# A change to a kernel

A Trainium2 kernel in raw Bass. Each change is traced through the code before it is run; then its result is given, and at the end why.

## The inputs

From the reference program:

~~~python
kernel_name = 'mk_flamingo_gated_d2_seqx_r4_9b6004'
~~~

The reference program's inputs, by name, type and shape:

~~~text
x: float32 [8, 256, 512]
ctx_2048: float32 [8, 256, 512]
g_xattn: float32 [2]
g_ffn: float32 [2]
L0_xattn_q_w: float32 [512, 512]
L0_xattn_q_b: float32 [512]
L0_xattn_k_w: float32 [512, 512]
L0_xattn_k_b: float32 [512]
L0_xattn_v_w: float32 [512, 512]
L0_xattn_v_b: float32 [512]
L0_xattn_k_img_w: float32 [512, 512]
L0_xattn_k_img_b: float32 [512]
L0_xattn_v_img_w: float32 [512, 512]
L0_xattn_v_img_b: float32 [512]
L0_xattn_o_w: float32 [512, 512]
L0_xattn_o_b: float32 [512]
L0_xattn_norm_q_w: float32 [512]
L0_xattn_norm_k_w: float32 [512]
L0_xattn_norm_k_img_w: float32 [512]
L0_ffn_w_gate: float32 [2048, 512]
L0_ffn_w_up: float32 [2048, 512]
L0_ffn_w_down: float32 [512, 2048]
L0_ffn_ln_weight: float32 [2048]
L1_xattn_Wq: float32 [512, 2048]
L1_xattn_Wk: float32 [512, 2048]
L1_xattn_Wv: float32 [512, 2048]
L1_xattn_Wo: float32 [2048, 512]
L1_ffn_ln1_w: float32 [512]
L1_ffn_ln2_w: float32 [512]
L1_ffn_kv_d_w: float32 [512, 128]
L1_ffn_q_d_w: float32 [512, 128]
L1_ffn_k_u_w: float32 [128, 256]
L1_ffn_v_u_w: float32 [128, 512]
L1_ffn_q_u_w: float32 [128, 256]
L1_ffn_rope_k_w: float32 [512, 256]
L1_ffn_rope_q_w: float32 [128, 256]
L1_ffn_o_w: float32 [512, 512]
L1_ffn_sh_gate: float32 [512, 256]
L1_ffn_sh_up: float32 [512, 256]
L1_ffn_sh_down: float32 [256, 512]
L1_ffn_r_gate: float32 [7, 512, 256]
L1_ffn_r_up: float32 [7, 512, 256]
L1_ffn_r_down: float32 [7, 256, 512]
L1_ffn_router_w: float32 [512, 7]
L1_ffn_router_b: float32 [7]
~~~

## The kernel

This version passes the check below. Parts that the changes do not touch are left out, as marked.

~~~python
from contextlib import ExitStack
import numpy as np
import concourse.bass as bass
from concourse import mybir
ALU = mybir.AluOpType
ACT = mybir.ActivationFunctionType
AX = mybir.AxisListType
F32 = mybir.dt.float32
F32R = mybir.dt.float32r
BF16 = mybir.dt.bfloat16
I32 = mybir.dt.int32
U32 = mybir.dt.uint32
P = 128
BATCH, SEQ, D = 8, 256, 512
TOK = BATCH * SEQ
TILES = TOK // P
TB = SEQ // P
C = D // P
NH = 16
ROUND = 12582912.0
# ... lines 21 to 30 left out
def wait_apart(eng, sem, value, begun):
    eng.wait_ge(sem, value)
    eng.wait_ge(begun, 1)
class Chain:
    def __init__(self, eng, sem, begun):
        self.eng, self.sem, self.begun, self.base, self.n = eng, sem, begun, 0, 0
    def turn(self, base):
        self.base, self.n = base, 0
    def step(self, ins):
        ins.then_inc(self.sem, 1)
        self.n += 1
    def wait(self):
        self.eng.wait_ge(self.sem, self.base + self.n)
def inverse_sqrt(dve, chain, out, var, tmp):
    chain.step(dve.tensor_scalar(out.bitcast(I32), var.bitcast(I32), -0.5, 1597463007.0, ALU.mult, ALU.add))
    for _ in range(3):
        chain.wait()
        chain.step(dve.tensor_tensor(tmp, out, out, ALU.mult))
        chain.wait()
        chain.step(dve.scalar_tensor_tensor(tmp, tmp, -0.5, var, ALU.mult, ALU.mult))
        chain.wait()
        chain.step(dve.scalar_tensor_tensor(out, tmp, 1.5, out, ALU.add, ALU.mult))
INVERSE_SQRT_STEPS = 10
class Norm:
    def __init__(self, nc, tag, x, begun, place, stats=None):
        self.x, self.begun, self.given = x, begun, stats is not None
        self.agg, self.var, self.rstd, self.tmp = (
            place(nc.sbuf_tensor(f"{tag}_ln_{n}", [P, TILES, *shape], F32))
            for n, shape in (("agg", (2,)), ("var", ()), ("rstd", ()), ("tmp", ())))
        self.stats = stats if self.given else place(nc.sbuf_tensor(f"{tag}_ln_stats", [P, TILES, 6], F32))
        self.stats_done, self.steps = nc.alloc_semaphore(f"{tag}_ln_stats_done"), nc.alloc_semaphore(f"{tag}_ln_steps")
    def find_spread(self, dve, chain, first, end):
        part = slice(first, end)
        if not self.given:
            with dve.Fori(first, end) as n:
                dve.bn_stats(self.stats[:, bass.ds(n, 1), :].rearrange("p o n -> p (o n)"), tile_of(self.x, n)).then_inc(self.stats_done, 1)
            dve.wait_ge(self.stats_done, end)
        for n in range(first, end):
            ins = dve.bn_aggr(self.agg[:, n, :], self.stats[:, n, :])
        chain.step(ins)
        chain.wait()
        chain.step(dve.tensor_scalar(self.var[:, part], self.agg[:, part, 1], LN_EPS, None, ALU.add))
        chain.wait()
        inverse_sqrt(dve, chain, self.rstd[:, part], self.var[:, part], self.tmp[:, part])
        chain.wait()
    def normalised(self, dve, out, n):
        return dve.tensor_scalar(out, tile_of(self.x, n), self.agg[:, bass.ds(n, 1), 0:1].rearrange("p o e -> p (o e)"),
                                 self.rstd[:, bass.ds(n, 1)], ALU.subtract, ALU.mult)
class Picks:
    def __init__(self, nc, ctx):
        def sb(name, shape, dt=F32):
            return ctx.enter_context(nc.sbuf_tensor(f"picks_{name}", shape, dt, side="right"))
# ... lines 83 to 92 stand in the diff
    return x[:, bass.ds(n, 1), :].rearrange("p o n -> p (o n)")
def chunks(bank):
    return bank.rearrange("p (c q) -> p c q", c=C)
class Attention:
    def __init__(self, nc, ctx, tag, begun, ident, units, scale, turned_buffers, causal=False):
        self.begun, self.ident, self.units, self.scale, self.buffers = begun, ident[:, :], units, scale, turned_buffers
        self.groups = units // TB
        self.causal = causal
        def sb(name, shape, dt=F32):
            return ctx.enter_context(nc.sbuf_tensor(f"{tag}_{name}", shape, dt))
        self.prob = sb("prob", [P, 2, 4, SEQ])
        self.prob_t = sb("prob_t", [P, turned_buffers, TB, 4, SEQ])
        self.peak, self.neg_peak, self.mass, self.inv_mass = (sb(n, [P, 2, 4]) for n in ("peak", "neg_peak", "mass", "inv_mass"))
        self.s_ps = ctx.enter_context(nc.psum_tensor(f"{tag}_s_ps", [P, 4, SEQ], F32))
        self.t_ps = ctx.enter_context(nc.psum_tensor(f"{tag}_t_ps", [P, TB, 512], F32))
        self.o_ps = ctx.enter_context(nc.psum_tensor(f"{tag}_o_ps", [P, 2, 512], F32))
        def sem(name):
            return nc.alloc_semaphore(f"{tag}_{name}")
        self.s_ready, self.peak_found, self.peak_done, self.exp_done = sem("s_ready"), sem("peak_found"), sem("peak_done"), sem("exp_done")
        self.mass_inverted, self.prob_done, self.t_ready = sem("mass_inverted"), sem("prob_done"), sem("t_ready")
        self.turned0, self.turned1 = sem("turned0"), sem("turned1")
        self.o_ready, self.o_hi_done, self.o_lo_done = sem("o_ready"), sem("o_hi_done"), sem("o_lo_done")
# ... lines 115 to 129 left out
    def find_peak(self, dve, b, u, scale=None):
        n, w = b * self.units + u, self.keys(u)
        for half in range(2):
# ... lines 133 to 135 left out
            dve.tensor_reduce(peak, self.s_ps[:, js, 0:w], AX.X, ALU.max).then_inc(self.peak_found, 1)
            dve.wait_ge(self.peak_found, 2 * n + (half + 1))
            if scale is None:
                ins = dve.tensor_scalar(neg_peak, peak, -self.scale, None, ALU.mult)
            else:
                ins = dve.tensor_scalar(neg_peak, peak, scale, -1.0, ALU.mult, ALU.mult)
            ins.then_inc(self.peak_done, 1)
    def exponentials(self, act, b, u, scale=None):
        n, w = b * self.units + u, self.keys(u)
        act.wait_ge(self.t_ready, at(b, TB * self.units, TB * (u - 1)))
        for j in range(4):
            if j % 2 == 0:
                act.wait_ge(self.peak_done, 2 * n + (j // 2 + 1))
            ins = act.activation(self.prob[:, u % 2, j, 0:w], self.s_ps[:, j, 0:w], ACT.Exp, bias=self.neg_peak[:, u % 2, j:j + 1],
                                 scale=self.scale if scale is None else scale, accum_out=self.mass[:, u % 2, j:j + 1])
            if j % 2 == 1:
                ins.then_inc(self.exp_done, 1)
    def invert_mass(self, dve, b, u):
        n = b * self.units + u
        for half in range(2):
            js = slice(2 * half, 2 * half + 2)
            dve.wait_ge(self.exp_done, 2 * n + (half + 1))
            dve.reciprocal(self.inv_mass[:, u % 2, js], self.mass[:, u % 2, js]).then_inc(self.mass_inverted, 1)
# ... lines 159 to 202 left out
    def output_low(self, dve, b, g, to, high, of):
        dve.wait_ge(self.o_hi_done, b * self.groups + g + 1)
        dve.tensor_tensor(to, of, f32(high), ALU.subtract).then_inc(self.o_lo_done, 1)
def image_attention(nc, x_res, ident, begun, x_dram, ctx_t, w_t, rows, gate, handed, picks):
# ... lines 207 to 209 left out
    QB, KB, VB, OB, NQ, NK = range(6)
# ... lines 211 to 218 left out
    with ExitStack() as ctx:
        def sb(name, shape, dt=F32):
            return ctx.enter_context(nc.sbuf_tensor(f"{tag}_{name}", shape, dt))
        def sem(name):
            return nc.alloc_semaphore(f"{tag}_{name}")
# ... lines 224 to 230 left out
        gate_sb, gain = sb("gate_sb", [P, 1]), sb("gain", [P, 1])
        ctx_f = sb("ctx_f", [P, C, SEQ])
        ctx_hi, ctx_lo = sb("ctx_hi", [P, C, SEQ], F32R), sb("ctx_lo", [P, C, SEQ], F32R)
        xt_hi, xt_lo = sb("xt_hi", [P, C, SEQ], F32R), sb("xt_lo", [P, C, SEQ], F32R)
        xn, qf, kf = sb("xn", [P, TB, D]), sb("qf", [P, TB, D]), sb("kf", [P, TB, D])
        qt_hi, qt_lo = sb("qt_hi", [P, C, SEQ], F32R), sb("qt_lo", [P, C, SEQ], F32R)
# ... lines 237 to 243 stand in the diff
        eps = sb("eps", [P, TB])
        neg_peak = sb("neg_peak", [P, TB, P])
        peak_t = sb("peak_t", [P, SEQ], F32R)
        pick_f = early_raw[:, 0, 0:2, :].rearrange("p a (b n) -> p (a b) n", b=2)
        stats, agg = sb("stats", [P, TB, 6]), sb("agg", [P, TB, 2])
# ... lines 249 to 252 left out
        raw_v = early_raw[:, :, :, :].rearrange("p a j s -> p (a j s)").rearrange("p (c n) -> p c n", c=C)
        raw = prob[:, :, :, :, :].rearrange("p a j t s -> p a (j t s)").rearrange("p a (c n) -> p a c n", c=C)
        s_ps = ctx.enter_context(nc.psum_tensor(f"{tag}_s_ps", [P, 4, TB, SEQ], F32))
# ... lines 256 to 264 left out
        row_done, gain_done, eps_done = sem("row_done"), sem("gain_done"), sem("eps_done")
# ... lines 266 to 268 left out
        xn_done, xt_hi_done, k_hat_done, q_hat_done = sem("xn_done"), sem("xt_hi_done"), sem("k_hat_done"), sem("q_hat_done")
        kt_hi_done, qt_hi_done, k_squared, q_squared = sem("kt_hi_done"), sem("qt_hi_done"), sem("k_squared"), sem("q_squared")
        s_ready, peak_done, st_ready, exp_done = sem("s_ready"), sem("peak_done"), sem("st_ready"), sem("exp_done")
        mass_half, w_ready = sem("mass_half"), sem("w_ready")
# ... lines 273 to 278 stand in the diff
        TURNS = range(-2, BATCH)
        FIRST_PLACES = (("q0", 1), ("q1", 1), ("v0", 1), ("v1", 1))
        PLACES = (("mt", 0), ("xt0", 1), ("v0", 1), ("xt1", 1), ("mean", -1), ("q0", 1), ("q1", 1), ("m0", 0), ("v1", 1), ("kt0", 1),
                  ("kt1", 1), ("n0", 0), ("qt0", 1), ("qt1", 1), ("m1", 0), ("k0", 2), ("n1", 0), ("k1", 2), ("o0", 0), ("o1", 0))
        use_of = {("xt0", 0): 0, ("xt1", 0): 1}
# ... lines 284 to 308 left out
        def await_ready(eng, name, s):
            eng.wait_ge(ring_ready, use_of[name, s] + 1)
# ... lines 311 to 313 left out
        def _(sp):
# ... lines 315 to 322 left out
            sp.dma_start(gate_sb[:, :], gate).then_inc(gate_in, 16)
# ... lines 324 to 331 left out
            def load_piece(k):
# ... lines 333 to 339 left out
                sp.dma_start(piece(k), handed.w_dram[n // PER_WEIGHT][:, cols]).then_inc(piece_in[r], 16)
# ... lines 341 to 375 left out
        def _(pool):
            def context_low(s):
# ... lines 378 to 380 left out
                pool.tensor_tensor(ctx_lo[:, :, :], ctx_f[:, :, :], f32(ctx_hi[:, :, :]), ALU.subtract).then_inc(ctx_lo_done, 1)
            def add_row(s):
                pool.wait_ge(xn_done, TB * s + TB)
                for t in range(TB):
                    ins = pool.tensor_tensor(x_res[:, s * TB + t, :], x_res[:, s * TB + t, :], row[:, OB, :], ALU.add)
                ins.then_inc(row_added, 1)
            def output_low(i, h):
                pool.wait_ge(o_hi_done, 2 * i + h + 1)
                pool.tensor_tensor(o_lo[:, 2 * h:2 * h + 2, :], o_f[:, :, :], f32(o_hi[:, 2 * h:2 * h + 2, :]),
                                   ALU.subtract).then_inc(o_lo_done, 1)
# ... lines 391 to 393 left out
            pool.memset(shifts[:, 1:2], -ROUND).then_inc(consts_done, 1)
# ... lines 395 to 405 left out
            for r in range(2):
# ... lines 407 to 410 left out
                ins = pool.memset(share[:, r, 1 - r:2 - r], 0.0)
            ins.then_inc(spread_done, 1)
            context_low(0)
            pool.wait_ge(w_hi_done[WV], 1)
            pool.tensor_tensor(w_lo[WV][:, :, :], raw_v, f32(w_hi[WV][:, :, :]), ALU.subtract).then_inc(w_lo_done[WV], 1)
# ... lines 416 to 624 left out
        def _(act):
# ... lines 626 to 684 left out
            def next_weights(i, place):
                for k in steps_of(i, place):
# ... lines 687 to 692 left out
                    else:
# ... lines 694 to 697 left out
                        act.activation(of, of, ACT.Identity, bias=shifts[:, 0:1], scale=inv_mean[:, w:w + 1]).then_inc(shifted, 1)
                        act.wait_ge(shifted, n + 1)
                        act.activation(of.bitcast(BF16)[:, 0:PIECE], of, ACT.Sign, bias=shifts[:, 1:2]).then_inc(rounded, 1)
# ... lines 701 to 710 left out
            act.activation(gain[:, :], gate_sb[:, :], ACT.Tanh).then_inc(gain_done, 1)
            for i in TURNS:
# ... lines 713 to 753 left out
                if now:
                    output_raw(i, 1)
                next_weights(i, 3)
# ... lines 757 to 765 stand in the diff
            def find_spread(s):
                kx_chain.turn((CHAIN + 2) * s)
                if here(s):
                    kx_chain.step(spread(s))
            def spread(s):
                dve.wait_ge(x_in[s - 4] if s >= 4 else (x_in0, x_in1, x_rest)[min(s, 2)], 16)
                for t in range(TB):
                    dve.bn_stats(stats[:, t, :], x_res[:, s * TB + t, :]).then_inc(stats_done, 1)
                dve.wait_ge(stats_done, TB * s + TB)
                for t in range(TB):
                    ins = dve.bn_aggr(agg[:, t, :], stats[:, t, :])
                return ins
            def normalise(s):
                if s > 0:
                    await_ready(dve, "xt1", s - 1)
                for t in range(TB):
                    dve.tensor_scalar(xn[:, t, :], x_res[:, s * TB + t, :], agg[:, t, 0:1], kx_rstd[:, TB + t:TB + t + 1],
                                      ALU.subtract, ALU.mult).then_inc(xn_done, 1)
            def key_scales(s):
                if here(s + 1):
                    kx_chain.wait()
                    dve.tensor_scalar(kx_var[:, TB:], agg[:, :, 1], LN_EPS, None, ALU.add)
                if s >= 0:
                    dve.wait_ge(k_squared, TB * s + TB)
                    ins = dve.scalar_tensor_tensor(kx_var[:, 0:TB], k_sum[:, :], 1.0 / D, eps[:, :], ALU.mult, ALU.add)
                else:
                    ins = dve.memset(kx_var[:, 0:TB], 1.0)
                kx_chain.step(ins)
                kx_chain.wait()
                inverse_sqrt(dve, kx_chain, kx_rstd[:, :], kx_var[:, :], kx_tmp[:, :])
                kx_chain.wait()
# ... lines 797 to 800 left out
            def query_scales(s):
                dve.wait_ge(q_squared, TB * s + TB)
                q_chain.turn(CHAIN * s + s)
                q_chain.step(dve.scalar_tensor_tensor(q_var[:, :], q_sum[:, :], 1.0 / D, eps[:, :], ALU.mult, ALU.add))
                q_chain.wait()
                inverse_sqrt(dve, q_chain, q_rstd[:, :], q_var[:, :], q_tmp[:, :])
                q_chain.wait()
# ... lines 808 to 819 left out
            def low(name, s, t, to, high, done):
                dve.wait_ge(done, TB * s + t + 1)
                cols = slice(t * P, (t + 1) * P)
                dve.tensor_tensor(to[:, :, cols], chunks(bank_of(f"{name}{t}", s)), f32(high[:, :, cols]),
                                  ALU.subtract).then_inc(free_of(f"{name}{t}", s), 1)
            def find_peak(s, c):
# ... lines 826 to 828 left out
                dve.tensor_reduce(neg_peak[:, :, c::HD].rearrange("p t j -> p j t"), s_ps[:, :, :, :], AX.X, ALU.max,
                                  negate=True).then_inc(peak_done, 1)
            def invert(i, h):
# ... lines 832 to 834 left out
                dve.reciprocal(inv_mass[:, :], bank_of(f"m{h}", i)[:, 0:SEQ]).then_inc(free_of(f"m{h}", i), 1)
# ... lines 836 to 840 left out
            def add_to_x(i, t):
                await_ready(dve, f"o{t}", i)
                dve.wait_ge(row_added, i + 1)
                x = x_res[:, i * TB + t, :]
                dve.scalar_tensor_tensor(x, bank_of(f"o{t}", i), gain[:, 0:1], x, ALU.mult, ALU.add).then_inc(free_of(f"o{t}", i), 1)
            def find_spread_after(i):
# ... lines 847 to 852 stand in the diff
                                  ALU.add).then_inc(free_of("mean", 0), 1)
                await_free(dve, "mean", 0)
                dve.tensor_scalar(handed.w_mean[:, :], total[:, :], 1.0 / (D * 2048), 1e-5, ALU.mult, ALU.max).then_inc(mean_steps, 2)
                dve.wait_ge(mean_steps, 2)
                dve.reciprocal(inv_mean[:, :], handed.w_mean[:, :]).then_inc(mean_steps, 1)
            dve.wait_ge(eps_done, 1)
            find_spread(0)
# ... lines 860 to 868 left out
            for i in TURNS:
                now, nxt, after = here(i), here(i + 1), here(i + 2)
                if i == -1:
                    dve.wait_ge(row_done, 1)
                if i >= 0 and nxt:
# ... lines 874 to 879 stand in the diff
                if i == 1:
                    mean_magnitudes()
                if nxt:
                    find_spread(i + 2)
# ... lines 884 to 892 left out
                if i == -1:
                    value(i + 1, 0)
                    dve.wait_ge(gain_done, 1)
                    dve.tensor_scalar(row[:, OB, :], row[:, OB, :], gain[:, 0:1], None, ALU.mult).then_inc(row_done, 1)
# ... lines 897 to 932 left out
def quantised_ffn(nc, x_res, ident, begun, handed, ln_row, gate, cross, cross_w):
# ... lines 934 to 937 left out
    with ExitStack() as ctx:
        def sb(name, shape, dt=F32):
            return ctx.enter_context(nc.sbuf_tensor(f"b_{name}", shape, dt))
# ... lines 941 to 952 stand in the diff
        junk = sb("junk", [P, 512], BF16)
        x_peak, x_scale = sb("x_peak", [P, TB]), sb("x_scale", [P, TB])
        up_scale, gate_scale = sb("up_scale", [P, 2, TB]), sb("gate_scale", [P, 2, TB])
# ... lines 956 to 963 left out
        d_ps = ctx.enter_context(nc.psum_tensor("b_d_ps", [P, 512], F32))
        gate_in, lnw_in, gain_done, ident_done = sem("gate_in"), sem("lnw_in"), sem("gain_done"), sem("ident_done")
        cross_in, cross_hi_done, cross_stats = sem("cross_in"), sem("cross_hi_done"), sem("cross_stats")
        steps, spread_found, centred, xn_done, spread_x, xq_done, xt_ready, xqt_done = (
            sem(n) for n in ("steps", "spread_found", "centred", "xn_done", "spread_x", "xq_done", "xt_ready", "xqt_done"))
        g_ready, u_ready, sg_done, h_done, hw_done, squared = (sem(n) for n in ("g_ready", "u_ready", "sg_done", "h_done", "hw_done", "squared"))
        spread_h, hq_done, ht_ready, ht_copied, d_ready, x_done, scales_done, down_done = (
            sem(n) for n in ("spread_h", "hq_done", "ht_ready", "ht_copied", "d_ready", "x_done", "scales_done", "down_done"))
# ... lines 972 to 980 left out
        def _(sp):
            sp.dma_start(gate_sb[:, :], gate).then_inc(gate_in, 16)
# ... lines 983 to 987 left out
        def _(pool):
            def weight(n, k):
                pool.wait_ge(h_done, n * NB + k + 1)
                if k == 0 and n >= 2:
                    pool.wait_ge(hq_done, n - 1)
# ... lines 993 to 999 stand in the diff
                for t in range(TB):
                    n = j * TB + t
                    pool.wait_ge(centred, n - 1)
                    pool.tensor_tensor(xn[:, t, :], xc[:, t, :], norm_of.rstd[:, n:n + 1].to_broadcast([P, D]), ALU.mult).then_inc(xn_done, 1)
# ... lines 1004 to 1011 left out
                    normalise((n + 3) // 2)
            pool.wait_ge(cross_hi_done, 1)
            pool.tensor_tensor(cross.wq_lo[:, :, :], cross.raw[:, 0], f32(cross.wq_hi[:, :, :]), ALU.subtract)
# ... lines 1015 to 1022 stand in the diff
                mm.then_inc(xt_ready, 1)
            def up(n, k):
                if k == 0:
                    pe.wait_ge(xqt_done, n // 2 + 1)
                m = n * NB + k
                for ps, w, free, ready in ((g_ps, w_gate, sg_done, g_ready), (u_ps, w_up, h_done, u_ready)):
                    if m >= 2:
                        pe.wait_ge(free, m - 1)
                    for c in range(C):
                        mm = pe.matmul(ps[:, k % 2, :], xqt[:, n // 2 % 2, c, n % 2, :], w[:, c, quarter(k)], start=c == 0, stop=c == C - 1)
# ... lines 1033 to 1058 left out
                    up(n, 2)
                    up(n, 3)
                if tile(n - 2):
                    down(n - 2)
# ... lines 1063 to 1069 stand in the diff
                act.wait_ge(xt_ready, j + 1)
                if j >= 2:
                    act.wait_ge(u_ready, 2 * (j - 1) * NB)
                act.activation(xqt[:, j % 2], xt_ps[:, :, :, :], ACT.Copy).then_inc(xqt_done, 1)
            def silu(n, k):
                m = n * NB + k
                if k == 0:
                    act.wait_ge(scales_done, n // 2 + 1)
# ... lines 1078 to 1080 left out
                act.activation(sg[:, k % 2, :], g_ps[:, k % 2, :], ACT.Silu, scale=gate_scale[:, n // 2 % 2, n % 2:n % 2 + 1]).then_inc(sg_done, 1)
# ... lines 1082 to 1087 left out
            def round_h(n):
# ... lines 1089 to 1091 left out
                act.activation(hq[:, n % 2, :], hw[:, n % 2, :], ACT.Copy, bias=-ROUND).then_inc(hq_done, 1)
            def copy_h(n, half):
                act.wait_ge(ht_ready, 2 * n + half + 1)
                if half == 0 and n > 0:
                    act.wait_ge(d_ready, n)
# ... lines 1097 to 1104 stand in the diff
                    silu(n, 1)
                    square(n, 0)
                if tile(n - 2):
                    copy_h(n - 2, 0)
# ... lines 1109 to 1119 left out
                if n % 2 == 0 and tile(n + 2):
                    round_x((n + 2) // 2)
                if n == TILES:
                    act.wait_ge(cross_in, 32)
                    act.activation(cross.wq_hi[:, :, :], cross.raw[:, 0], ACT.Copy).then_inc(cross_hi_done, 1)
        @block.vector
# ... lines 1126 to 1132 stand in the diff
                chain.wait()
                chain.step(dve.reciprocal(x_scale[:, :], x_peak[:, :]))
                dve.tensor_scalar(up_scale[:, j % 2, :], x_peak[:, :], w_mean[:, 1:2], None, ALU.mult)
                dve.tensor_scalar(gate_scale[:, j % 2, :], x_peak[:, :], w_mean[:, 0:1], None, ALU.mult).then_inc(scales_done, 1)
            def spread_x_out(j):
                chain.wait()
                for t in range(TB):
                    dve.tensor_scalar(xn[:, t, :], xn[:, t, :], x_scale[:, t:t + 1], ROUND, ALU.mult, ALU.add).then_inc(spread_x, 1)
            def gated(n, k):
                m = n * NB + k
                if k == 0:
                    dve.wait_ge(scales_done, n // 2 + 1)
# ... lines 1145 to 1149 left out
                dve.scalar_tensor_tensor(h[:, n % 2, quarter(k)], u_ps[:, k % 2, :], up_scale[:, n // 2 % 2, n % 2:n % 2 + 1], sg[:, k % 2, :],
                                         ALU.mult, ALU.mult).then_inc(h_done, 1)
            def find_peak(n, half):
                dve.wait_ge(hw_done, n * NB + 2 * half + 2)
                chain.step(dve.tensor_reduce(h_peak[:, n % 2, half:half + 1], hw[:, n % 2, half * F // 2:(half + 1) * F // 2], AX.X, ALU.max,
                                             apply_absolute_value=True))
            def invert_deviation(n):
                one = slice(n % 2, n % 2 + 1)
                rstd, tmp, half = h_rstd[:, one], h_tmp[:, one], h_half[:, one]
                dve.wait_ge(squared, n * NB + NB)
                chain.step(dve.tensor_reduce(sq_all[:, one], sq_sum[:, n % 2, :], AX.X, ALU.add))
                chain.wait()
                dve.tensor_reduce(h_all[:, one], h_peak[:, n % 2, :], AX.X, ALU.max)
                chain.step(dve.tensor_scalar(h_var[:, one], sq_all[:, one], 1.0 / F, RMS_EPS, ALU.mult, ALU.add))
                chain.wait()
                dve.tensor_scalar(half, h_var[:, one], -0.5, None, ALU.mult)
                chain.step(dve.tensor_scalar(rstd.bitcast(I32), h_var[:, one].bitcast(I32), -0.5, 1597463007.0, ALU.mult, ALU.add))
                for _ in range(3):
                    chain.wait()
                    chain.step(dve.scalar_tensor_tensor(tmp, rstd, half, rstd, ALU.mult, ALU.mult))
                    chain.wait()
                    chain.step(dve.scalar_tensor_tensor(rstd, tmp, 1.5, rstd, ALU.add, ALU.mult))
            def find_scales(n):
                one = slice(n % 2, n % 2 + 1)
                chain.wait()
                chain.step(dve.tensor_scalar(h_all[:, one], h_all[:, one], h_rstd[:, one], 1e-5, ALU.mult, ALU.max))
                chain.wait()
                chain.step(dve.reciprocal(h_scale[:, one], h_all[:, one]))
                dve.tensor_scalar(down_scale[:, n % 4:n % 4 + 1], h_all[:, one], down_gain[:, 0:1], None, ALU.mult).then_inc(down_done, 1)
                chain.wait()
                chain.step(dve.tensor_scalar(h_scale[:, one], h_scale[:, one], h_rstd[:, one], 127.0, ALU.mult, ALU.mult))
            def spread_out(n):
                chain.wait()
                dve.tensor_scalar(hw[:, n % 2, :], hw[:, n % 2, :], h_scale[:, n % 2:n % 2 + 1], ROUND, ALU.mult, ALU.add).then_inc(spread_h, 1)
            def add_to_x(n):
                dve.wait_ge(d_ready, n + 1)
                dve.wait_ge(down_done, n + 1)
# ... lines 1187 to 1200 stand in the diff
                if tile(n - 1):
                    find_scales(n - 1)
                if tile(n):
# ... lines 1204 to 1208 left out
                if n % 2 == 0 and tile(n + 2):
                    find_x_scales((n + 2) // 2)
                if tile(n):
                    gated(n, 2)
                if n % 2 == 0 and tile(n + 2):
                    spread_x_out((n + 2) // 2)
# ... lines 1215 to 1222 left out
                if n == TILES + 1:
                    dve.wait_ge(cross_stats, 2 * TB)
                    cross.find_spread(dve, chain, 0, 2 * TB)
                    cross.normalise(dve, x_res, 0)
LATENT_PARTS = (2 * C * P, 3 * (D // 2) + D)
class CrossHanded:
    def __init__(self, nc, ctx):
        def sb(name, shape, dt=F32):
            return ctx.enter_context(nc.sbuf_tensor(f"bc_{name}", shape, dt, side="right"))
        lat, up = LATENT_PARTS
        words = 2 * C * D + TB * D
        sb("early", [P, words])
        base = self.base = nc.sbuf_top
        def place(name, shape, dt, word):
            return nc.alloc_sbuf_tensor_at(f"bc_{name}", shape, dt, offset=base + 4 * word)
        self.raw, self.xn = place("raw", [P, 2, C, D], F32, 0), place("xn", [P, TB, D], F32, 2 * C * D)
        latent = place("latent", [P, 2 * lat + 2 * up], F32R, 0)
        self.latent_hi, self.latent_lo = [latent[:, 0:lat], latent[:, 2 * lat:2 * lat + up]], [latent[:, lat:2 * lat], latent[:, 2 * lat + up:]]
        self.ln = place("ln", [P, D], F32, words - D)
        self.wq_hi, self.wq_lo = sb("wq_hi", [P, C, D], F32R), sb("wq_lo", [P, C, D], F32R)
        self.late_hi, self.late_lo = (w[:, :, :].rearrange("p c n -> p (c n)") for w in (self.wq_hi, self.wq_lo))
        self.xt_hi, self.xt_lo = sb("xt_hi", [P, C, SEQ], F32R), sb("xt_lo", [P, C, SEQ], F32R)
        self.lat_hi, self.lat_lo = sb("lat_hi", [P, 2, SEQ], F32R), sb("lat_lo", [P, 2, SEQ], F32R)
        self.row_var, self.row_rstd, self.row_tmp = (sb(n, [P, 2, TILES]) for n in ("row_var", "row_rstd", "row_tmp"))
        self.shift, self.ratio = sb("shift", [P, TILES]), sb("ratio", [P, TILES])
        self.stats, self.agg = sb("stats", [P, TILES, 6]), sb("agg", [P, TILES, 2])
        self.var, self.rstd, self.tmp = (sb(n, [P, TILES]) for n in ("var", "rstd", "tmp"))
    def tile_stats(self, dve, x_res, n):
        return dve.bn_stats(self.stats[:, n, :], x_res[:, n, :])
    def find_spread(self, dve, chain, first, end):
        part = slice(first, end)
        for n in range(first, end):
            ins = dve.bn_aggr(self.agg[:, n, :], self.stats[:, n, :])
        chain.step(ins)
        chain.wait()
        chain.step(dve.tensor_scalar(self.var[:, part], self.agg[:, part, 1], LN_EPS, None, ALU.add))
        chain.wait()
        inverse_sqrt(dve, chain, self.rstd[:, part], self.var[:, part], self.tmp[:, part])
        chain.wait()
    def find_row_scales(self, dve, chain, first, end):
        part = slice(first, end)
        for n in range(first, end):
            ins = dve.bn_aggr(self.agg[:, n, :], self.stats[:, n, :])
        chain.step(ins)
        chain.wait()
        dve.tensor_scalar(self.row_var[:, 0, part], self.agg[:, part, 1], LN_EPS, None, ALU.add)
        chain.step(dve.tensor_scalar(self.row_var[:, 1, part], self.agg[:, part, 1], 1.0 + LN_EPS, LN_EPS * LN_EPS, ALU.mult, ALU.add))
        chain.wait()
        rstd = self.row_rstd[:, :, part]
        inverse_sqrt(dve, chain, rstd, self.row_var[:, :, part], self.row_tmp[:, :, part])
        chain.wait()
        dve.scalar_tensor_tensor(self.shift[:, part], self.agg[:, part, 0], -1.0, rstd[:, 0, :], ALU.mult, ALU.mult)
        chain.step(dve.tensor_tensor(self.ratio[:, part], rstd[:, 0, :], rstd[:, 1, :], ALU.mult))
        chain.wait()
        return dve.tensor_tensor(self.ratio[:, part], self.ratio[:, part], self.row_var[:, 0, part], ALU.mult)
    def normalise(self, dve, x_res, s):
        for t in range(TB):
            n = s * TB + t
            ins = dve.tensor_scalar(self.xn[:, t, :], x_res[:, n, :], self.agg[:, n, 0:1], self.rstd[:, n:n + 1], ALU.subtract, ALU.mult)
        return ins
def cross_attention(nc, x_res, ident, begun, handed, xnt_dram, ctx_t, w_t, gate, latent_w, latent_ln):
# ... lines 1284 to 1291 left out
    with ExitStack() as ctx:
        def sb(name, shape, dt=F32):
            return ctx.enter_context(nc.sbuf_tensor(f"c_{name}", shape, dt))
        def sem(name):
            return nc.alloc_semaphore(f"c_{name}")
        raw, xn = handed.raw, handed.xn
        w_hi = [handed.wq_hi] + [sb(f"w_hi{n}", [P, C, D], F32R) for n in (WK, WV, WO)]
        w_lo = [handed.wq_lo] + [sb(f"w_lo{n}", [P, C, D], F32R) for n in (WK, WV, WO)]
        gate_sb, gain = sb("gate_sb", [P, 1]), sb("gain", [P, 1])
# ... lines 1301 to 1312 left out
        gate_in, gain_done, w_in, w_hi_done, w_lo_done = sem("gate_in"), sem("gain_done"), [sem("w_in0"), sem("w_in1")], sem("w_hi_done"), sem("w_lo_done")
        xt_in, ctx_in, xt_hi_done, xt_lo_done, stored = (sem(n) for n in ("xt_in", "ctx_in", "xt_hi_done", "xt_lo_done", "stored"))
        ctx_hi_done, ctx_lo_done, ring_ready, ring_free = sem("ctx_hi_done"), sem("ctx_lo_done"), sem("ring_ready"), [sem("ring_free0"), sem("ring_free1")]
        xn_done, stats_done, chain_steps = sem("xn_done"), sem("stats_done"), sem("chain_steps")
        latent_in, ln_in, rope_in, latent_hi_done, latent_lo_done, rope_hi_done = (
            sem(n) for n in ("latent_in", "ln_in", "rope_in", "latent_hi_done", "latent_lo_done", "rope_hi_done"))
        scales_done, rows_done, scaled, turned_hi_done, lat_hi_done = (
            sem(n) for n in ("scales_done", "rows_done", "scaled", "turned_hi_done", "lat_hi_done"))
# ... lines 1321 to 1336 left out
        def await_ready(eng, name, s):
            eng.wait_ge(ring_ready, use_of[name, s] + 1)
# ... lines 1339 to 1344 left out
        def _(sp):
# ... lines 1346 to 1350 left out
            def store_turned(s):
                await_free(sp, "xt0", s)
                await_free(sp, "xt1", s)
# ... lines 1354 to 1620 left out
        def _(dve):
# ... lines 1622 to 1648 left out
            for s in TURNS:
# ... lines 1650 to 1713 left out
                if s == LATENT + 5:
                    dve.wait_ge(ln_in, 16)
                    for t in range(TB):
                        dve.wait_ge(rows_done, t + 1)
                        ins = dve.scalar_tensor_tensor(rows[:, t, :], rows[:, t, :], handed.ratio[:, t:t + 1], handed.ln[:, :], ALU.mult, ALU.mult)
# ... lines 1719 to 1726 left out
class ExpertHanded:
    def __init__(self, nc, ctx, late_base, expert_words):
        def sb(name, shape, dt=F32):
            return ctx.enter_context(nc.sbuf_tensor(f"el_{name}", shape, dt))
        self.router = sb("router", [P, C, 8])
        self.ln = sb("ln", [P, D])
        self.var, self.rstd, self.tmp = (sb(n, [P, TILES]) for n in ("var", "rstd", "tmp"))
        self.gate, self.bias, self.gain = sb("gate", [P, 8]), sb("bias", [P, 8]), sb("gain", [P, 8])
        base = nc.sbuf_base + 4 * TB * D
        self.w_hi = nc.alloc_sbuf_tensor_at("el_w_hi", [P, expert_words], F32R, offset=base)
        self.raw = nc.alloc_sbuf_tensor_at("el_raw", [P, expert_words], F32, offset=base + 4 * expert_words)
        self.w_lo = nc.alloc_sbuf_tensor_at("el_w_lo", [P, expert_words], F32R, offset=late_base)
        self.r = nc.alloc_sbuf_tensor_at("el_r", [P, 2, TB, D], F32, offset=late_base + 4 * expert_words)
# ... lines 1740 to 1745 left out
    def normalise(self, dve, h_res, b):
        for t in range(TB):
            n = b * TB + t
            ins = dve.scalar_tensor_tensor(self.r[:, b % 2, t, :], h_res[:, n, :], self.rstd[:, n:n + 1], self.ln[:, :], ALU.mult, ALU.mult)
        return ins
def latent_attention(nc, x_res, h_res, h_sq, ident, begun, handed, picks, w_dram, rope_dram, late, expert_dram, expert_rows):
# ... lines 1752 to 1763 left out
    with ExitStack() as ctx:
        def sb(name, shape, dt=F32):
            return ctx.enter_context(nc.sbuf_tensor(f"d_{name}", shape, dt))
        def sem(name):
            return nc.alloc_semaphore(f"d_{name}")
# ... lines 1769 to 1789 left out
        s_ps = ctx.enter_context(nc.psum_tensor("d_s_ps", [P, 4, 512], F32))
# ... lines 1791 to 1806 left out
        stats_done, steps, scales_done, y_done, a_done = (sem(n) for n in ("stats_done", "steps", "scales_done", "y_done", "a_done"))
# ... lines 1808 to 1814 left out
        gain_done = sem("gain_done")
# ... lines 1816 to 1833 left out
        def await_ready(eng, name, s):
            eng.wait_ge(ring_ready, use_of[name, s] + 1)
# ... lines 1836 to 1856 left out
        def _(pool):
# ... lines 1858 to 1884 left out
            def cut(i, c):
                n = C * i + c
                pool.wait_ge(exp_done, 2 * n + 2)
                for t in range(TB):
                    block = prob[:, n % PROBS, :, t * SEQ:t * SEQ + P]
                    ins = pool.affine_select(out=block, in_=block, compare_op=ALU.is_ge, fill=0.0, base=0,
# ... lines 1891 to 2382 left out
def expert_ffn(nc, x_res, h_res, h_sq, ident, begun, early, w_dram, out, rows_dram):
    ROUTED = w_dram.shape[0] - 1
    I = w_dram.shape[2] // (3 * C)
# ... lines 2386 to 2400 left out
    with ExitStack() as ctx:
        def sb(name, shape, dt=F32):
            return ctx.enter_context(nc.sbuf_tensor(f"e_{name}", shape, dt))
        def at_top(name, shape, dt=F32):
            return ctx.enter_context(nc.sbuf_tensor(f"e_{name}", shape, dt, side="right"))
        def sem(name):
            return nc.alloc_semaphore(f"e_{name}")
# ... lines 2408 to 2417 left out
        gain = early.gain
# ... lines 2419 to 2429 left out
        g_ps, u_ps, d_ps, t_ps = (ctx.enter_context(nc.psum_tensor(f"e_{n}_ps", [P, 2, 512], F32)) for n in ("g", "u", "d", "t"))
# ... lines 2431 to 2441 left out
        before, ones, row_no = (raw[:, 1, k * P:(k + 1) * P] for k in range(2, 5))
# ... lines 2443 to 2452 left out
        steps, r_done, t_ready, rt_hi_done, rt_done = (sem(n) for n in ("steps", "r_done", "t_ready", "rt_hi_done", "rt_done"))
# ... lines 2454 to 2760 left out
        def _(dve):
            chain = Chain(dve, steps, begun)
            def norm(b):
# ... lines 2764 to 2779 left out
            def step(ins):
                chain.step(ins)
                chain.wait()
# ... lines 2783 to 2863 left out
            def up_low(s):
                hi, lo = (far_hi, far_lo) if s % 2 else (w_hi[:, :], w_lo[:, :])
                dve.wait_ge(up_hi_done, s)
                dve.tensor_tensor(lo[:, 0:UP], landing(s)[:, 0:UP], f32(hi[:, 0:UP]), ALU.subtract).then_inc(up_lo_done, 1)
            def down_low(s):
                hi, lo = (far_hi, far_lo) if s % 2 else (w_hi[:, :], w_lo[:, :])
                dve.wait_ge(down_hi_done, s)
                dve.tensor_tensor(lo[:, UP:], landing(s)[:, UP:], f32(hi[:, UP:]), ALU.subtract).then_inc(down_lo_done, 1)
            def add_h(n):
                dve.scalar_tensor_tensor(x_res[:, n, :], h_res[:, n, :], gain[:, 0:1], x_res[:, n, :], ALU.mult, ALU.add).then_inc(h_added, 1)
# ... lines 2874 to 2881 left out
            def low(n):
                dve.wait_ge(hi_done, n + 1)
                dve.tensor_tensor(act_lo[:, n % 2, :, :].rearrange("p k q -> p (k q)"), act_f[:, :],
                                  f32(act_hi[:, n % 2, :, :]).rearrange("p k q -> p (k q)"), ALU.subtract).then_inc(lo_done, 1)
            def take(n):
# ... lines 2887 to 2898 left out
                else:
                    if n == BATCH - 1:
                        dve.wait_ge(h_added, TB)
                    for t in range(TB):
                        x = x_res[:, n * TB + t, :]
                        ins = dve.scalar_tensor_tensor(x, d_ps[:, t, :], gain[:, 0:1], x, ALU.mult, ALU.add)
                    ins.then_inc(d_free, 1)
            def rows_low(n):
                j = n - FIRST
                for t in range(TB):
# ... lines 2909 to 2912 left out
                    dve.tensor_tensor(xt_lo[:, j % 2, :, here], chunks(t_ps[:, t, :]), f32(xt_hi[:, j % 2, :, here]),
                                      ALU.subtract).then_inc(xt_lo_done, 1)
            dve.memset(prob[:, :, :], -1.0)
            early.find_rstd(dve, chain, h_sq, TILES - TB, TILES)
            for b in range(BATCH):
                split_low(b)
                if b == 0:
                    dve.wait_ge(router_hi_done, 1)
                    dve.tensor_tensor(router_lo, router_raw, f32(router_hi), ALU.subtract).then_inc(router_done, 1)
# ... lines 2922 to 2928 left out
            dve.tensor_tensor(w_lo[:, UP:], early.raw[:, UP:], f32(w_hi[:, UP:]), ALU.subtract).then_inc(shared_lo_done, 1)
# ... lines 2930 to 2957 left out
def decoder(nc, a, out):
    with ExitStack() as ctx:
        x_res = ctx.enter_context(nc.sbuf_tensor("x_res", [P, TILES, D], F32))
        ident = ctx.enter_context(nc.sbuf_tensor("ident", [P, P], F32))
        begun = ctx.enter_context(nc.semaphore("begun"))
        blank = ctx.enter_context(nc.semaphore("blank"))
        with nc.Block() as block:
            @block.gpsimd
            def _(pool):
                pool.memset(ident[:, :], 0.0).then_inc(blank, 1)
                pool.wait_ge(blank, 1)
                pool.affine_select(out=ident[:, :], in_=ident[:, :], compare_op=ALU.not_equal, fill=1.0, base=0,
                                   pattern=[[-1, P]], channel_multiplier=1).then_inc(begun, 1)
        xnt_dram = nc.dram_tensor("xnt_scratch", (BATCH, P, C, SEQ), F32, kind="Internal").ap()
# ... lines 2972 to 2978 stand in the diff
                with nc.cleanup_on_exit():
                    quantised_ffn(nc, x_res, ident, begun, handed, a["b_ln"], a["g_ffn0"], cross, a["c_w"])
            with nc.cleanup_on_exit():
                cross_attention(nc, x_res, ident, begun, cross, xnt_dram, a["ctx_t"], a["c_w"], a["g_xattn1"], a["d_w"], a["d_ln"])
            h_res = ctx.enter_context(nc.sbuf_tensor("h_res", [P, TILES, D], F32))
            h_sq = ctx.enter_context(nc.sbuf_tensor("h_sq", [P, TILES], F32))
            late = ExpertHanded(nc, ctx, cross.base, a["e_w"].shape[2])
            with nc.cleanup_on_exit():
                latent_attention(nc, x_res, h_res, h_sq, ident, begun, cross, picks, a["d_w"], a["rope"], late, a["e_w"][0],
                                 (a["e_ln"], a["router"], a["g_ffn1"], a["router_b"]))
        rows_dram = nc.dram_tensor("rows_scratch", (TOK, D), F32, kind="Internal").ap()
        with nc.cleanup_on_exit():
            expert_ffn(nc, x_res, h_res, h_sq, ident, begun, late, a["e_w"], out, rows_dram)
# ... lines 2992 to 3004 left out
def layouts(i):
# ... lines 3006 to 3010 left out
    a["b_w"] = np.stack([rows_on_partitions(i[f"L0_ffn_w_{n}"].T).reshape(P, -1) for n in ("gate", "up", "down")])
# ... lines 3012 to 3038 left out
~~~

## The check

Each version is built for the chip and then run in the instruction-level simulator with its race detector on. The run must end, and the outputs must be finite and agree with the reference within bounds. A version can fail by a data race, a semaphore race, a deadlock, NaN or inf, wrong values, a read of memory that it has not written, or a refusal by the build. The simulator fills memory that was never written with NaN and refuses most reads of bytes that still belong to an earlier tile. The race detector takes semaphore waits and drains, with what follows from them, as order. Queue order serves between TensorE's matmuls and transposes, except in the row-tile case below; on another engine it does not order a compute instruction's write after an earlier compute instruction's read, whatever the distance. It also counts as data races, when nothing orders them, two engines on one PSUM bank and 32-partition quadrant, reads included; two matmuls from different row tiles of one tiling mode into one bank and quadrant; and two Pool instructions in which different Q7 cores both read or both write the same 16 partitions, the cores being counted from each operand's start partition. A wait on an engine's compute instruction covers its earlier compute instructions. Most reads of SBUF or PSUM bytes last written under another tensor's name are refused, padding included.

## Change 1, to the kernel above

~~~diff
--- before.py
+++ after.py
@@ -83,10 +83,13 @@
         self.pick, self.share, self.spread = sb("pick", [P, C, P], F32R), sb("share", [P, 2, D // NH]), sb("spread", [P, 2, P])
 PER_WEIGHT = 8
 class Handed:
-    def __init__(self, nc, ctx, w_dram):
+    def __init__(self, nc, ctx, w_dram, x_res, begun):
         self.wq = ctx.enter_context(nc.sbuf_tensor("ab_wq", [P, 3 * 2 * C * D], F32R))
         self.w_mean = ctx.enter_context(nc.sbuf_tensor("ab_w_mean", [P, 3], F32))
         self.stats = ctx.enter_context(nc.sbuf_tensor("ab_stats", [P, TILES, 6], F32))
+        self.norm = Norm(nc, "b", x_res, begun, ctx.enter_context, self.stats)
+        self.xq = ctx.enter_context(nc.sbuf_tensor("ab_xq", [P, TB, D], BF16))
+        self.x_peak, self.x_scale = (ctx.enter_context(nc.sbuf_tensor(f"ab_{n}", [P, TB], F32)) for n in ("x_peak", "x_scale"))
         self.w_dram = w_dram
         self.wq_dram = nc.dram_tensor("wq_scratch", (3, P, PER_WEIGHT * 1024), BF16, kind="Internal").ap()
 def tile_of(x, n):
@@ -237,7 +240,7 @@
         kt_hi, kt_lo = sb("kt_hi", [P, C, SEQ], F32R), sb("kt_lo", [P, C, SEQ], F32R)
         v = sb("v", [P, 2, TB, D])
         prob = sb("prob", [P, 2, 4, TB, SEQ])
-        early_raw = sb("early_raw", [P, 2, 4, SEQ])
+        early_raw = nc.alloc_sbuf_tensor_at("a_early_raw", [P, 2, 4, SEQ], F32, offset=nc.sbuf_base)
         o_hi, o_lo = sb("o_hi", [P, C, SEQ], F32R), sb("o_lo", [P, C, SEQ], F32R)
         o_f, inv_mass = sb("o_f", [P, 2, SEQ]), sb("inv_mass", [P, SEQ])
         pick, share, spread_f = picks.pick, picks.share, picks.spread
@@ -273,6 +276,7 @@
         o_raw_done, o_hi_done, o_lo_done = sem("o_raw_done"), sem("o_hi_done"), sem("o_lo_done")
         row_added, x_done, kx_steps, q_steps, stats_done = (
             sem("row_added"), sem("x_done"), sem("kx_steps"), sem("q_steps"), sem("stats_done"))
+        next_steps, next_spread = sem("next_steps"), sem("next_spread")
         block = ctx.enter_context(nc.Block())
         def here(s):
             return 0 <= s < BATCH
@@ -757,9 +761,12 @@
                 if now:
                     output_high(i, 1)
                 next_weights(i, 4)
+                if i == BATCH - 1:
+                    act.wait_ge(next_spread, TB)
+                    act.activation(handed.xq[:, :, :], xn[:, :, :], ACT.Copy, bias=-ROUND)
         @block.vector
         def _(dve):
-            kx_chain, q_chain = Chain(dve, kx_steps, begun), Chain(dve, q_steps, begun)
+            kx_chain, q_chain, next_chain = Chain(dve, kx_steps, begun), Chain(dve, q_steps, begun), Chain(dve, next_steps, begun)
             def weights_low(n, of):
                 dve.wait_ge(w_hi_done[n], 1)
                 dve.tensor_tensor(w_lo[n][:, :, :], of, f32(w_hi[n][:, :, :]), ALU.subtract).then_inc(w_lo_done[n], 1)
@@ -847,6 +854,22 @@
                 await_free(dve, "o1", i)
                 for t in range(TB):
                     dve.bn_stats(handed.stats[:, i * TB + t, :], x_res[:, i * TB + t, :])
+            def quantise_first():
+                norm = handed.norm
+                norm.find_spread(dve, next_chain, 0, TILES - TB)
+                await_ready(dve, "xt1", BATCH - 1)
+                for t in range(TB):
+                    ins = dve.tensor_scalar(xn[:, t, :], x_res[:, t, :], norm.agg[:, t, 0:1], norm.rstd[:, t:t + 1], ALU.subtract, ALU.mult)
+                next_chain.step(ins)
+                next_chain.wait()
+                next_chain.step(dve.tensor_reduce(handed.x_peak[:, :], xn[:, :, :], AX.X, ALU.max, apply_absolute_value=True))
+                next_chain.wait()
+                next_chain.step(dve.tensor_scalar(handed.x_peak[:, :], handed.x_peak[:, :], 1e-5, 1.0 / 127.0, ALU.max, ALU.mult))
+                next_chain.wait()
+                next_chain.step(dve.reciprocal(handed.x_scale[:, :], handed.x_peak[:, :]))
+                next_chain.wait()
+                for t in range(TB):
+                    dve.tensor_scalar(xn[:, t, :], xn[:, t, :], handed.x_scale[:, t:t + 1], ROUND, ALU.mult, ALU.add).then_inc(next_spread, 1)
             def mean_magnitudes():
                 await_ready(dve, "mean", 0)
                 dve.tensor_reduce(total[:, :], bank_of("mean", 0)[:, 0:PIECES].rearrange("p (w k) -> p w k", w=3), AX.X,
@@ -874,6 +897,8 @@
                     low("xt", i + 1, 0, xt_lo, xt_hi, xt_hi_done)
                 if i >= 1:
                     find_spread_after(i - 1)
+                if i == BATCH - 1:
+                    quantise_first()
                 if i >= 0 and nxt:
                     value(i + 1, 0)
                     low("xt", i + 1, 1, xt_lo, xt_hi, xt_hi_done)
@@ -941,12 +966,12 @@
         def sem(name):
             return nc.alloc_semaphore(f"b_{name}")
         w_mean = handed.w_mean
-        gate_sb, gain, down_gain = sb("gate_sb", [P, 1]), sb("gain", [P, 1]), sb("down_gain", [P, 1])
+        gate_sb, gain, down_gain, warm = (sb(n, [P, 1]) for n in ("gate_sb", "gain", "down_gain", "warm"))
         lnw = sb("lnw", [P, F])
         ident_b = sb("ident_b", [P, P], BF16)
-        norm_of = Norm(nc, "b", x_res, begun, ctx.enter_context, handed.stats)
+        norm_of = handed.norm
         xn, xc = sb("xn", [P, TB, D]), sb("xc", [P, TB, D])
-        xq, xqt = sb("xq", [P, TB, D], BF16), sb("xqt", [P, 2, C, TB, P], BF16)
+        xq, xqt = handed.xq, sb("xqt", [P, 2, C, TB, P], BF16)
         sg = sb("sg", [P, 2, 512])
         h, hw, hq = sb("h", [P, 2, F]), sb("hw", [P, 2, F]), sb("hq", [P, 2, F], BF16)
         hqt = sb("hqt", [P, FC, P], BF16)
@@ -993,7 +1018,8 @@
                 cols = quarter(k)
                 pool.tensor_tensor(hw[:, n % 2, cols], h[:, n % 2, cols], lnw[:, cols], ALU.mult).then_inc(hw_done, 1)
             def normalise(j):
-                pool.wait_ge(xq_done, j)
+                if j > 1:
+                    pool.wait_ge(xq_done, j - 1)
                 for t in range(TB):
                     n = j * TB + t
                     pool.tensor_tensor(xc[:, t, :], x_res[:, n, :], norm_of.agg[:, n, 0:1].to_broadcast([P, D]), ALU.subtract).then_inc(centred, 1)
@@ -1015,8 +1041,9 @@
         @block.tensor
         def _(pe):
             def turn_x(j):
-                pe.wait_ge(xq_done, j + 1)
-                pe.wait_ge(xqt_done, j)
+                if j > 0:
+                    pe.wait_ge(xq_done, j)
+                    pe.wait_ge(xqt_done, j)
                 for t in range(TB):
                     for c in range(C):
                         mm = pe.transpose(xt_ps[:, c, t, :], xq[:, t, c * P:(c + 1) * P], ident_b[:, :])
@@ -1063,7 +1090,7 @@
         @block.scalar
         def _(act):
             def round_x(j):
-                act.wait_ge(spread_x, j * TB + TB)
+                act.wait_ge(spread_x, j * TB)
                 act.wait_ge(xt_ready, j)
                 act.activation(xq[:, :, :], xn[:, :, :], ACT.Copy, bias=-ROUND).then_inc(xq_done, 1)
             def copy_x(j):
@@ -1097,8 +1124,8 @@
                 act.activation(hqt[:, half * FC // 2:(half + 1) * FC // 2, :], ht_ps[:, half], ACT.Copy).then_inc(ht_copied, 1)
             act.wait_ge(gate_in, 16)
             act.activation(gain[:, :], gate_sb[:, :], ACT.Tanh).then_inc(gain_done, 1)
-            round_x(0)
             copy_x(0)
+            act.activation(warm[:, :], gain[:, :], ACT.Silu)
             for n in range(PERIODS):
                 if tile(n):
                     silu(n, 0)
@@ -1126,7 +1153,7 @@
         def _(dve):
             chain = Chain(dve, steps, begun)
             def find_x_scales(j):
-                dve.wait_ge(xn_done, j * TB + TB)
+                dve.wait_ge(xn_done, j * TB)
                 chain.step(dve.tensor_reduce(x_peak[:, :], xn[:, :, :], AX.X, ALU.max, apply_absolute_value=True))
                 chain.wait()
                 chain.step(dve.tensor_scalar(x_peak[:, :], x_peak[:, :], 1e-5, 1.0 / 127.0, ALU.max, ALU.mult))
@@ -1187,14 +1214,11 @@
                 x = x_res[:, n, :]
                 dve.scalar_tensor_tensor(x, d_ps[:, :], down_scale[:, n % 4:n % 4 + 1], x, ALU.mult, ALU.add).then_inc(x_done, 1)
             dve.tensor_copy(ident_b[:, :], ident[:, :]).then_inc(ident_done, 1)
-            norm_of.find_spread(dve, Chain(dve, norm_of.steps, begun), 0, TILES)
-            for t in range(TB):
-                ins = dve.tensor_scalar(xn[:, t, :], x_res[:, t, :], norm_of.agg[:, t, 0:1], norm_of.rstd[:, t:t + 1], ALU.subtract, ALU.mult)
-                ins.then_inc(xn_done, 1)
+            dve.tensor_scalar(up_scale[:, 0, :], handed.x_peak[:, :], w_mean[:, 1:2], None, ALU.mult)
+            dve.tensor_scalar(gate_scale[:, 0, :], handed.x_peak[:, :], w_mean[:, 0:1], None, ALU.mult).then_inc(scales_done, 1)
+            norm_of.find_spread(dve, Chain(dve, norm_of.steps, begun), TILES - TB, TILES)
             dve.wait_ge(gain_done, 1)
             dve.tensor_scalar(down_gain[:, :], w_mean[:, 2:3], gain[:, 0:1], 1.0 / 127.0, ALU.mult, ALU.mult).then_inc(spread_found, 1)
-            find_x_scales(0)
-            spread_x_out(0)
             for n in range(PERIODS):
                 if tile(n):
                     gated(n, 0)
@@ -2972,7 +2996,7 @@
         with ExitStack() as bc:
             picks = Picks(nc, bc)
             with ExitStack() as ab:
-                handed = Handed(nc, ab, a["b_w"])
+                handed = Handed(nc, ab, a["b_w"], x_res, begun)
                 with nc.cleanup_on_exit():
                     image_attention(nc, x_res, ident, begun, a["x"], a["ctx_t"], a["a_w"], a["a_rows"], a["g_xattn0"], handed, picks)
                 cross = CrossHanded(nc, bc)
~~~

### Trace

Step 1. The diff, in order.
- `Handed` takes `x_res` and `begun`, and owns `norm` (tag "b", given stats), `xq` [P, 2, 512] BF16, `x_peak` and `x_scale`.
- `early_raw` moves to a fixed place at `nc.sbuf_base`, under the next tensors `o_hi` and `o_lo`.
- New semaphores `next_steps` and `next_spread`.
- The scalar engine ends turn 7 with a rounding of `xn` into `handed.xq`.
- The vector engine gains `next_chain` and `quantise_first`, called in turn 7 just after `find_spread_after(i - 1)`.
- In the FFN, `norm_of` and `xq` come from `handed`, and `warm` is new.
- The counts of `normalise`, `turn_x`, `round_x` and `find_x_scales` drop by one block.
- `round_x(0)`, `find_x_scales(0)` and `spread_x_out(0)` go, and a warming Silu arrives.
- The FFN finds the spread for tiles 14 and 15 only.
- The call of `Handed` is adapted.

Step 2. Space. The additions to `Handed` are agg 128 B, three 64 B rows, xq 2048 B and two small scalars, about 2.4 KiB per partition. `early_raw` was 2*4*256*4 = 8192 B and no longer advances the base, so image attention shrinks. In the FFN the tensors only move to another owner. Space is no concern.

Step 3. Does the alias of `early_raw` break a read? `o_hi` is C*SEQ*4 = 4096 B and `o_lo` the same, so together they cover exactly 8192 B. The printed readers are early: `pool.tensor_tensor(w_lo[WV]..., raw_v, ...)` before the turns, and `pick_f`. `o_lo` is written after `pool.wait_ge(o_hi_done, 2 * i + h + 1)`, which depends on an attention output and so on the V weights. The matmul's wait on `w_lo_done[WV]` and the reader of `pick_f` are in left-out lines. Nothing printed contradicts the order.

Step 4. `xn` in turn 7. `normalise(8)` does not run, since `here(8)` is false. The new write comes after `await_ready(dve, "xt1", BATCH - 1)`. PLACES gives xt1 an offset of 1, so that use is filled in turn 6 and the wait ends. It covers the transposes that read the old `xn`. Inside, write, reduce, scale and reciprocal each have `next_chain.step` followed by `wait`, and the in-place spread follows a wait as well. The scalar engine waits `next_spread` to 2, and exactly two increments are made. No cycle is visible.

Step 5. Inputs of `quantise_first`. It begins `norm.find_spread(dve, next_chain, 0, TILES - TB)`, so end is 14. `self.given` is true, so the branch with `dve.wait_ge(self.stats_done, end)` is skipped. The first instructions are therefore `bn_aggr(self.agg[:, n, :], self.stats[:, n, :])` for n = 0 to 13.

Who writes the stats? `find_spread_after(i)` issues `dve.bn_stats(handed.stats[:, i * TB + t, :], ...)` with no `then_inc`. For turns 1 to 6 it writes tiles 0 to 11, and later waits on vector instructions (the next `await_free(dve, "o1", i)` waits on an `add_to_x`) cover these.

In turn 7, `find_spread_after(6)` waits for o1 of 6, then issues bn_stats for tiles 12 and 13. The very next lines are `if i == BATCH - 1: quantise_first()`. The queue is bn_stats 12, bn_stats 13, bn_aggr 0, ..., bn_aggr 12, bn_aggr 13. The first wait is `chain.wait()` after the last bn_aggr.

Does anything order the stats write of tile 12 before its read? The only wait nearby stands before the bn_stats. The Trainium skill on VectorE says that the pipeline drain does not make a same-engine read-after-write safe, and that a semaphore is the compiler's treatment. It also says one intervening vector instruction removed the stale data, and here thirteen lie between. So the data on the chip would probably be right, but the detector takes waits and drains as order.

Before the change this read was in the next kernel, behind a block boundary. The image kernel's own `find_spread` places `dve.wait_ge(stats_done, TB * s + TB)` between the same two instructions. This one has no such wait and stays open as a fault.

Step 6. FFN counts. `xn_done` is now raised by Pool only, from block 1: 2 after block 1. `find_x_scales(1)` waits 2 and block 7 waits 14. `spread_x` starts with block 1, and `round_x(1)` waits 2. `xq_done` is 1 after `round_x(1)`, and `turn_x(1)` waits 1. `normalise(1)` writes a fresh `xn` with no earlier reader. `normalise(2)` waits `xq_done` 1, which is `round_x(1)`'s read. `centred` for n = 2 waits 1 after one increment. The counts agree.

Step 7. `scales_done`: the first gets its increment from the new pair, reading `handed.x_peak` and `w_mean`, both written in the earlier kernel. `gated(0, 0)` waits 1. `find_x_scales(1)` brings 2. Tiles 14 and 15 get agg and rstd from the new `find_spread` with `norm_of.steps`, which image attention leaves at 0. Pool reaches `normalise(7)` after `xq_done` 6, which follows from vector work behind that spread. Sound.

Step 8. `turn_x(0)` reads `xq` without a wait, across the kernel boundary. `ident_b` still needs `ident_done`; that wait is in left-out lines.

Step 9. `act.activation(warm[:, :], gain[:, :], ACT.Silu)`: `gain` was written by the scalar engine's Tanh, which raises `gain_done`. Between them stands only `copy_x(0)`, whose `act.wait_ge(xt_ready, j + 1)` waits on TensorE. TensorE's printed waits do not include `gain_done`. This is a second same-engine read after write with no wait on the writer. The passing code guards its own cases: `dve.wait_ge(down_done, n + 1)` for `down_scale`, and `dve.wait_ge(h_added, TB)`, both far from the vector engine's own write.

Step 10. Weighing. Counts, space and values trace well. Two reads lack an ordering wait: bn_aggr of tiles 12 and 13, met first, and the warming Silu. Both are in the instruction stream of every run. The doubt is whether the detector accepts queue order for a read after a write with instructions in between; the values would then be right. The forecast is a data race on `ab_stats` in turn 7.

Verdict before the run: it fails with a data race (chance of passing: 38 in 100).

### Result

The version failed with a data race.

~~~text
RaceCondition: Single-core race (core 0)
READ(ab_stats) without proper synchronization with prior op WRITE(ab_stats) which is DVE instruction #466, but this READ is only synchronized with DVE instructions through #465.
Prior Instruction I-5835 : DVE BNStats wait:S[a_ring_free1]>=49 out=[dt.float32@ab_stats_set+72:[[96, 128], [1, 6]]] in=[dt.float32@x_res_set+6144:[[8192, 128], [1, 512]]] 
Current Instruction I-5849 : DVE BNStatsAggregate out=[dt.float32@b_ln_agg_set+24:[[32, 128], [1, 2]]] in=[dt.float32@ab_stats_set+72:[[96, 128], [1, 6]]] 
~~~

## Trying a fix

Step 5 found this: `ab_stats` offset 72 is tile 12 (72/6), written by DVE #466 after its `a_ring_free1` wait of 49; I-5849 reads it, covered only through #465. Tile 13 shares the fault. The stats need a counted wait, as does step 9's Silu on `gain`.

~~~diff
--- before.py
+++ after.py
@@ -854,7 +854,10 @@
                 await_free(dve, "o1", i)
                 for t in range(TB):
-                    dve.bn_stats(handed.stats[:, i * TB + t, :], x_res[:, i * TB + t, :])
-            def quantise_first():
+                    ins = dve.bn_stats(handed.stats[:, i * TB + t, :], x_res[:, i * TB + t, :])
+                return ins
+            def quantise_first(last_stats):
                 norm = handed.norm
+                next_chain.step(last_stats)
+                next_chain.wait()
                 norm.find_spread(dve, next_chain, 0, TILES - TB)
                 await_ready(dve, "xt1", BATCH - 1)
@@ -896,8 +899,8 @@
                 if i >= 0 and nxt:
                     low("xt", i + 1, 0, xt_lo, xt_hi, xt_hi_done)
-                if i >= 1:
+                if i == BATCH - 1:
+                    quantise_first(find_spread_after(i - 1))
+                elif i >= 1:
                     find_spread_after(i - 1)
-                if i == BATCH - 1:
-                    quantise_first()
                 if i >= 0 and nxt:
                     value(i + 1, 0)
@@ -1126,4 +1129,5 @@
             act.activation(gain[:, :], gate_sb[:, :], ACT.Tanh).then_inc(gain_done, 1)
             copy_x(0)
+            act.wait_ge(gain_done, 1)
             act.activation(warm[:, :], gain[:, :], ACT.Silu)
             for n in range(PERIODS):
~~~

The second bn_stats of turn 7 now raises `next_steps`, and the wait for 1 covers tiles 12 and 13 before any bn_aggr. The chain counts on from 1, so its later waits stay matched. The scalar wait counts the Tanh's own increment, so it cannot block. The remaining risk is a hidden fault: the alias of `early_raw`, or a left-out wait on one of the shifted counts in the FFN. Chance of passing: 82 in 100.

The patched version passed the check.

The run confirms that the ordered stats read passes the check; the patched version was not run on a chip. For the check, the patch cures the fault: one wait, for the second `bn_stats` of turn 7, covers the earlier one too. It gives up only that `bn_aggr` of tiles 0 to 11 could start before these two end. The `gain_done` wait mends the other place the code shows, but no run tested it alone.

## Why change 1 failed

The wait on `a_ring_free1` stands on the writer itself, so it covers only what came before it. The message thus decides that vector queue order does not order this read after the write. In the passing kernel the stats were read in the following kernel, past the exit of image attention, and that boundary protected them.

On the chip, the skill page on VectorE says the drain does not make such a read safe, but that one intervening vector instruction removed the stale reads it measured. Here thirteen intervene, so harm is unlikely; not run.

On a chip. Only the checker objects to this; by the code and the pages no harm to the result on a chip follows (not run).

The trace in hindsight. Step 5 decided it, and its thirteen intervening instructions recount correctly.

One remark in step 2 is false: "In the FFN the tensors only move to another owner". `warm` is new there, and `x_peak` and `x_scale` remain in the FFN beside the handed ones; the space verdict stands.

The result settles the doubt of step 10: the detector does not accept queue order for this read, even thirteen instructions later.

The failing run did not reach step 9's second fault, the warming Silu reading `gain`. It is likely a race by the same rule; the patched version adds `act.wait_ge(gain_done, 1)` before it. Steps 3 and 8 left points to left-out lines; the patched version passed with both unchanged.

To carry over. When a change moves a same-engine read from a later kernel into the one that writes the bytes, check that a drain, or a wait, direct or through another engine's waits, for an increment of the last write or of a later compute instruction of that engine, stands between the last write and the first read of those bytes; a wait placed before the writes does not cover them.
